# A change to a kernel

A Trainium2 kernel in raw Bass. Each change is traced through the code before it is run; then its result is given, and at the end why.

## The inputs

From the reference program:

~~~python
kernel_name = 'mk_prb_d1_jaxref_r8_5bf8eb'
_drawn_inputs = setup_inputs
def setup_inputs(seed: int=0):
    np.random.seed(seed)
    _w = jnp.asarray
    def _L0_attn_setup():
        import jax, jax.numpy as jnp
        import numpy as np
        import math
        HIDDEN = 256
        NUM_HEADS = 16
        HEAD_SIZE = HIDDEN // NUM_HEADS
        BATCH = 2
        SEQ = 256
        key = jax.random.key(seed)
        k_x, k_wq, k_bq, k_wo, k_bo = jax.random.split(key, 5)
        scale_in = 1.0 / math.sqrt(HIDDEN)
        return {'x': jax.random.normal(k_x, (BATCH, SEQ, HIDDEN), dtype=jnp.float32), 'Wqkv': jax.random.normal(k_wq, (HIDDEN, 3 * HIDDEN), dtype=jnp.float32) * scale_in, 'bqkv': jax.random.normal(k_bq, (3 * HIDDEN,), dtype=jnp.float32) * 0.01, 'Wo': jax.random.normal(k_wo, (HIDDEN, HIDDEN), dtype=jnp.float32) * scale_in, 'bo': jax.random.normal(k_bo, (HIDDEN,), dtype=jnp.float32) * 0.01}
    _L0_attn_in = _L0_attn_setup()
    def _L0_ffn_setup():
        import jax, jax.numpy as jnp
        import numpy as np
        _FP8_DTYPE = jnp.float8_e4m3fn
        _FP8_MAX = 448.0
        key = jax.random.key(seed)
        k_x, k_w = jax.random.split(key)
        B, S, IN, OUT = (2, 1024, 256, 256)
        x = jax.random.normal(k_x, (B, S, IN), dtype=jnp.float32)
        w_f32 = jax.random.normal(k_w, (OUT, IN), dtype=jnp.float32) * 0.02
        weight = w_f32.astype(_FP8_DTYPE)
        weight_scale = jnp.asarray(1.5, dtype=jnp.float32)
        input_scale = jnp.asarray(0.75, dtype=jnp.bfloat16)
        return {'x': x, 'weight': weight, 'weight_scale': weight_scale, 'input_scale': input_scale}
    _L0_ffn_in = _L0_ffn_setup()
    _d = {'L0_attn_x': _L0_attn_in['x'], 'L0_attn_Wqkv': _L0_attn_in['Wqkv'], 'L0_attn_bqkv': _L0_attn_in['bqkv'], 'L0_attn_Wo': _L0_attn_in['Wo'], 'L0_attn_bo': _L0_attn_in['bo'], 'L0_ffn_weight': _L0_ffn_in['weight'], 'L0_ffn_weight_scale': _L0_ffn_in['weight_scale'], 'L0_ffn_input_scale': _L0_ffn_in['input_scale']}
    _x0 = _d['L0_attn_x']
    _d['L0_attn_x'] = jax.random.normal(jax.random.fold_in(jax.random.key(seed), 1), (8, 256, 256), dtype=_x0.dtype)
    del _x0
    return _d
def setup_inputs(seed=0):
    import zlib
    import numpy as np
    out = dict(_drawn_inputs(seed))
    spreads = {}
    factors = {'L0_attn_bqkv': 5.51, 'L0_attn_bo': 6.672}
    for name, (base, spread) in spreads.items():
        noise = np.random.default_rng([zlib.crc32(name.encode()), seed]).standard_normal(out[name].shape)
        drawn = base * np.exp(spread * noise) if base else spread * noise
        out[name] = jnp.asarray(drawn.astype(out[name].dtype))
    for name, factor in factors.items():
        out[name] = (out[name] * factor).astype(out[name].dtype)
    return out
~~~

## The kernel

This version passes the check below. Parts that the changes do not touch are left out, as marked.

~~~python
from contextlib import ExitStack
import concourse.bass as bass
from concourse import mybir
ALU = mybir.AluOpType
ACT = mybir.ActivationFunctionType
AX_X = mybir.AxisListType.X
BF16 = mybir.dt.bfloat16
FP16 = mybir.dt.float16
F32 = mybir.dt.float32
I32 = mybir.dt.int32
U8 = mybir.dt.uint8
U16 = mybir.dt.uint16
P = 128
B = 8
S = 256
D = 256
H = 16
HD = D // H
TB = S // P
KT = D // P
HALF = H // 2
SLOTS = 6
EPS = 1e-5
SCALE = HD ** -0.5
MASKED = -10000.0 / SCALE
FP8_MAX = 448.0
PARTS = 3
Q_ROWS = (0, 0, 1, 0, 1, 2)
K_ROWS = (0, 1, 0, 2, 1, 0)
BLOCKS = len(Q_ROWS)
PROD = HD * BLOCKS
STACKS = 3
FIXED_ROWS = 32
ROW_MAX = PROD
ROW_MASK = PROD + PARTS
MB = 5
MASK_ROWS = -(-P // MB)
K_SOFT = PROD + PARTS
K_MAX = ROW_MASK + MASK_ROWS
G = 2.0 ** 24
MASK_C = 16.0
NVC = HD + 1
USES = {
# ... lines 44 to 46 left out
EARLY = B - 2
USES_BEFORE = {"A": [("k", 0), ("k", 1)], "B": [("xT", 0), ("q", 0), ("xT", 1), ("q", 1), ("v", 0)]}
FIRST, LAST = -1, B + 1
class Step:
    def __init__(self, n):
        self.n, self.like, self.par = n, n, n % 2
    def has(self, off):
        return 0 <= self.like + off < B
    def uses(self, bank):
        uses = [(who, off) for who, off in USES[bank]
                if self.has(off) and (who, self.like + off) not in USES_BEFORE[bank]]
        if bank == "A" and self.like == EARLY + 1:
            uses.remove(("max_h1", 0))
        return uses
    def does(self, name):
        return name in [who for bank in "AB" for who, _ in self.uses(bank)]
    def use_before(self, bank, name):
        uses = self.uses(bank)
        at = [who for who, _ in uses].index(name)
        if at:
            return uses[at - 1][0], self.n + uses[at - 1][1]
        for back in range(1, self.like - FIRST + 1):
            uses = Step(self.n - back).uses(bank)
            if uses:
                return uses[-1][0], self.n - back + uses[-1][1]
        return USES_BEFORE[bank][-1]
def all_steps(eng, run):
    for n in range(FIRST, LAST + 1):
        run(Step(n))
def wait(eng, sem, value):
    if value > 0:
        eng.wait_ge(sem, value)
def build(nc, x, wqkv, bqkv, wo, bo, w8, w8_scale, in_scale, out):
    ctx = ExitStack()
    with ctx:
        def sb(name, shape, dt=F32):
            return ctx.enter_context(nc.sbuf_tensor(name, shape, dt))
        def psum(name, shape, dt=F32):
            return ctx.enter_context(nc.psum_tensor(name, shape, dt))
        def sem(name):
            return ctx.enter_context(nc.semaphore(name))
        ident = sb("ident", [P, P])
# ... lines 89 to 91 left out
        fixed_q = sb("fixed_q", [FIXED_ROWS, TB, P], BF16)
        fixed_k = sb("fixed_k", [FIXED_ROWS, TB, P], BF16)
# ... lines 94 to 110 left out
        w8T = sb("w8T", [P, KT, D], BF16)
# ... lines 112 to 114 left out
        inv_in_scale = sb("inv_in_scale", [P, 1])
        ffn_scale = sb("ffn_scale", [P, 1])
        NT = B * TB
        x_all = sb("x_all", [P, NT, D])
        stats = sb("stats", [P, NT, 6])
        mean_var = sb("mean_var", [P, NT, 2])
        var_eps = sb("var_eps", [P, NT])
        std = sb("std", [P, NT])
        rstd0 = sb("rstd0", [P, NT])
        rstd_sq = sb("rstd_sq", [P, NT])
        rstd_e = sb("rstd_e", [P, NT])
        rstd_f = sb("rstd_f", [P, NT])
        rstd = sb("rstd", [P, NT])
# ... lines 128 to 137 left out
        q_stack = sb("q_stack", [P, STACKS, H, S], BF16)
        k_stack = sb("k_stack", [P, STACKS, H, S], BF16)
# ... lines 140 to 157 left out
        ps1 = psum("ps1", [P, 1024])
        ps2 = psum("ps2", [P, 1024])
        pso = psum("pso", [P, 2, 2, S])
        bank = {"A": psum("bankA", [P, 512]), "B": psum("bankB", [P, 512])}
        x_landed = [sem(f"x{g}_landed") for g in range(3)]
        w_landed, bqk_landed, ffn_landed = sem("w_landed"), sem("bqk_landed"), sem("ffn_landed")
        wv_landed, proj_landed = sem("wv_landed"), sem("proj_landed")
        floor_ready = sem("floor_ready")
        const_ready, pool_chain = sem("const_ready"), sem("pool_chain")
        w_ordered = sem("w_ordered")
        init_dve = sem("init_dve")
        bqk_ready, bqk_mm, bqk_col_ready = sem("bqk_ready"), sem("bqk_mm"), sem("bqk_col_ready")
        v_ones_ready = sem("v_ones_ready")
        bias_mm, bv_T_ready, out_bias_ready = sem("bias_mm"), sem("bv_T_ready"), sem("out_bias_ready")
        std_ready = sem("std_ready")
        dve_chain, w8_mm, w8T_ready = sem("dve_chain"), sem("w8_mm"), sem("w8T_ready")
# ... lines 174 to 177 left out
        part2_ready, split_ready = sem("part2_ready"), sem("split_ready")
# ... lines 179 to 195 left out
                "suffix": (masked_ready, 2, 2),
                "o0": (norm_step, 6, 1), "o1": (norm_step, 6, 4),
                "norm_o0": (oT_ready, 2, 1), "norm_o1": (oT_ready, 2, 2),
                "ffn": (y1_ready, 1, 1), "proj": (y_ready, 1, 1)}
        FIXED_DMAS = 2
        BLOCK_DMAS = 2 * BLOCKS
        WARM_UP = 18
        NEG = 4
        CONSTS = 3
        X_GROUPS = ((0, TB), (TB, 2 * TB), (2 * TB, B * TB))
        def stack_full(b):
            turns = b // STACKS
            return 16 * (FIXED_DMAS + BLOCK_DMAS * (turns + 1) + turns)
        def split(eng, b, par, qk):
            j = "qk".index(qk)
            pt, r = parts[qk], rest[qk]
            wait(eng, rest_ready, 2 * b + j + 1)
            eng.tensor_scalar(pt[:, par, 1], r[:], 1.0, 1.0, ALU.mult, ALU.mult).then_inc(part2_ready, 1)
            wait(eng, part2_ready, 2 * b + j + 1)
            for k in range(KT):
                ins = eng.tensor_tensor(pt[:, par, 2, k], r[:, k], pt[:, par, 1, k], ALU.subtract)
            ins.then_inc(split_ready, 1)
        def upper(words):
            return words.bitcast(BF16)[..., 1::2]
        def neg_cols(half, t):
            return upper(neg[:, half, t].rearrange("p r h -> p (r h)"))
# ... lines 222 to 224 left out
        def _(sp):
            def load_x(g):
                lo, hi = X_GROUPS[g]
                sp.dma_start(x_all[:, lo:hi, :], x_tok[:, lo:hi, :]).then_inc(x_landed[g], 16)
            def fixed_in_stack(i):
                for dst, rows in ((k_stack, fixed_k), (q_stack, fixed_q)):
                    sp.dma_start(dst[ROW_MAX:ROW_MAX + FIXED_ROWS, i],
                                 rows[:].rearrange("r t p -> r (t p)").unsqueeze(1).to_broadcast([FIXED_ROWS, H, S])
                                 ).then_inc(stack_landed[i], 16)
# ... lines 234 to 243 left out
            for t, src in ((in_scale_bf[:], in_scale.partition_broadcast(P)),
                           (w8_scale_f[:], w8_scale.partition_broadcast(P)),
                           (w8_raw[:], w8.bitcast(U8).rearrange("(k p) n -> p k n", p=P))):
                sp.dma_start(t, src).then_inc(ffn_landed, 16)
            sp.dma_start(wqkv_sb[:, :, 2 * D:], w_in[:, :, 2 * D:]).then_inc(wv_landed, 16)
            sp.dma_start(bv_all[:], bqkv[2 * D:3 * D].partition_broadcast(P)).then_inc(wv_landed, 16)
            load_x(2)
            sp.dma_start(bo_all[:], bo.partition_broadcast(P)).then_inc(proj_landed, 16)
            sp.dma_start(wo_sb[:], wo.rearrange("(k p) n -> p k n", p=P)).then_inc(proj_landed, 16)
            sp.wait_ge(const_ready, 2)
            def blocks(b, qk, part):
                stack = (q_stack, k_stack)["qk".index(qk)]
                for i, held in enumerate((Q_ROWS, K_ROWS)["qk".index(qk)]):
                    if held == part:
                        sp.dma_start(stack[i:PROD:BLOCKS, b % STACKS].rearrange("d (h o) t -> d h (o t)", o=2),
                                     parts[qk][:, b % 2, part].rearrange("p o t -> p (o t)")
                                     ).then_inc(stack_landed[b % STACKS], 16)
            def to_stack(b):
                if b >= STACKS:
                    sp.wait_ge(ph2_mm, SLOTS * (b - STACKS + 1))
                    sp.dma_start(q_stack[ROW_MAX:ROW_MASK, b % STACKS],
                                 fixed_q[0:PARTS].rearrange("r t p -> r (t p)").unsqueeze(1).to_broadcast([PARTS, H, S])
                                 ).then_inc(stack_landed[b % STACKS], 16)
                for j, qk in enumerate("qk"):
                    sp.wait_ge(part1_ready, 2 * b + j + 1)
                    blocks(b, qk, 0)
                for j, qk in enumerate("qk"):
                    sp.wait_ge(part2_ready, 2 * b + j + 1)
                    blocks(b, qk, 1)
                    sp.wait_ge(split_ready, 2 * b + j + 1)
                    blocks(b, qk, 2)
            def max_to_stack(b, par, half):
                wait(sp, max_rows_ready, 2 * b + half + 1)
                sp.dma_start(q_stack[ROW_MAX:ROW_MASK, b % STACKS, HALF * half:HALF * half + HALF, :],
                             max_rows[:, half, :]).then_inc(max_landed[half], 16)
# ... lines 279 to 288 left out
                if st.does("xT"):
                    to_stack(n + 2)
                if st.has(1):
                    max_to_stack(n + 1, 1 - p, 0)
            fixed_in_stack(0)
            to_stack(0)
            fixed_in_stack(1)
            to_stack(1)
            fixed_in_stack(2)
            all_steps(sp, run)
            for par in range(2):
                sp.wait_ge(out_landed[par], 16 + 16 * B // 2)
        @block.gpsimd
        def _(pool):
            steps = [0]
            def link(ins):
                steps[0] += 1
                ins.then_inc(pool_chain, 1)
                pool.wait_ge(pool_chain, steps[0])
# ... lines 308 to 312 left out
            link(pool.affine_select(out=ident[:], in_=ident[:], compare_op=ALU.not_equal, fill=1.0,
                                    base=0, pattern=[[-1, P]], channel_multiplier=1))
            pool.tensor_copy(ident_bf[:], ident[:]).then_inc(const_ready, 1)
            link(pool.memset(fixed_k[0:PARTS], 1.0))
            link(pool.affine_select(out=fixed_q[:], in_=fixed_q[:], compare_op=ALU.is_ge, fill=G,
                                    base=MB * PARTS, pattern=[[0, TB], [1, P]], channel_multiplier=-MB))
            for j in range(MB):
# ... lines 320 to 324 left out
                if j < MB - 1:
                    link(ins)
            ins.then_inc(const_ready, 1)
            pool.affine_select(out=later[:], in_=later[:], compare_op=ALU.is_gt, fill=0.0,
                               base=0, pattern=[[-1, P]], channel_multiplier=1).then_inc(const_ready, 1)
            link(pool.memset(neg_floor[:], -MASKED))
            pool.affine_select(out=neg_floor[:, TB - 1], in_=neg_floor[:, TB - 1], compare_op=ALU.not_equal,
# ... lines 332 to 350 left out
            def round_x(b, par):
                wait(pool, quant_dve, 4 * b + 4)
                for k in range(KT):
                    ins = pool.tensor_tensor(x_sum[:, k], x_clip[:, par, k], x_big[:, par, k], ALU.add)
                ins.then_inc(quant_pool, 1)
                wait(pool, quant_pool, 2 * b + 1)
                wait(pool, ffn_mm, b - 1)
                for k in range(KT):
                    ins = pool.tensor_tensor(xq[:, par, k], x_sum[:, k], x_big[:, par, k], ALU.subtract)
                ins.then_inc(quant_pool, 1)
            def residual(b):
                wait(pool, y1_ready, b)
                for t in range(TB):
                    ins = pool.tensor_tensor(xb[:, t], x_all[:, TB * b + t, :], out_bias[:], ALU.add)
                ins.then_inc(xb_ready, 1)
            def run(st):
# ... lines 367 to 383 left out
                    causal(n, 5)
                if st.like == 0:
                    residual(1)
            pool.wait_ge(split_ready, 2)
            for qk in "qk":
                split(pool, 1, 1, qk)
            round_x(0, 0)
            pool.wait_ge(out_bias_ready, 1)
            for g in range(3):
                pool.wait_ge(x_landed[g], 16)
            residual(0)
            all_steps(pool, run)
        @block.scalar
        def _(act):
            def square_roots(g):
                lo, hi = X_GROUPS[g]
                act.wait_ge(init_dve, 2 * g + 1)
                act.activation(std[:, lo:hi], var_eps[:, lo:hi], ACT.Sqrt).then_inc(std_ready, 1)
            def exponentials(st, b, i):
                c = SLOTS * b + i
                act.wait_ge(ph2_mm, c + 1)
                wait(act, pv_mm, c - SLOTS + 1)
                ps = ps1 if st.like == B - 1 and i % 2 else ps2
                act.activation(probs[:, i, :], ps[:], ACT.Exp, scale=SCALE).then_inc(exp_done, 1)
            def part1(b, par, qk, bk):
                j = "qk".index(qk)
                act.wait_ge((q_mm, k_mm)[j], b + 1)
                if b >= 2:
                    act.wait_ge(stack_landed[(b - 2) % STACKS], stack_full(b - 2))
                for half in range(2):
                    ins = act.activation(parts[qk][:, par, 0, half, :], bank[bk][:, half * S:half * S + S],
                                         ACT.Identity, bias=bqk_col[:, 2 * half + j:2 * half + j + 1])
                ins.then_inc(part1_ready, 1)
            def values_out(b, par):
                act.wait_ge(v_mm, b + 1)
                wait(act, pv_mm, SLOTS * (b - 1))
                wait(act, suffix_mm, b - 1)
                act.activation(v_sb[:, par, :, :, 0:HD], bank["B"][:].rearrange("p (t h d) -> p t h d", t=TB, h=H),
                               ACT.Copy).then_inc(v_ready, 1)
            def o_out(b, half):
                c = 2 * b + half
                act.wait_ge(pv_mm, SLOTS * b + 3 * half + 3)
                wait(act, o_mm, c - 1)
                act.activation(o_raw[:, half], pso[:, half], ACT.Copy).then_inc(o_raw_ready, 1)
            def oT_out(st, b, half, bk):
                c = 2 * b + half
                act.wait_ge(oT_mm, c + 1)
                wait(act, proj_mm, b - 1)
                src = (ps1[:, 512:512 + S], ps2[:, 0:S])[half] if st.like == B else bank[bk][:, 0:S]
                act.activation(oT[:, 1 - st.par, half], src, ACT.Copy).then_inc(oT_ready, 1)
            def max_out(b, par, half, bk):
                c = 2 * b + half
                act.wait_ge(neg_step, NEG * c + NEG)
                wait(act, masked_ready, 2 * (b - 1))
                act.activation(e_sb[:, par, :, HALF * half:HALF * half + HALF], e_arg[:, half], ACT.Exp,
                               scale=SCALE).then_inc(e_ready, 1)
                act.wait_ge(max_mm, c + 1)
                wait(act, max_landed[half], 16 * b)
                src = bank[bk].ap() if bk else ps1[:]
                act.activation(max_rows[:, half, :], src.bitcast(BF16)[0:PARTS * HALF, 0:S],
                               ACT.Copy).then_inc(max_rows_ready, 1)
            def xT_out(b, par):
                act.wait_ge(xT_mm, b + 1)
                wait(act, v_mm, b - 1)
                wait(act, quant_dve, 4 * (b - 2) + 1)
                act.activation(xT[:, par], bank["B"][:].rearrange("p (k s) -> p k s", k=KT), ACT.Copy).then_inc(xT_ready, 1)
            def no_next_batch(st):
                n = st.n
                exponentials(st, n, 0)
                exponentials(st, n, 1)
                o_out(n - 1, 1)
                oT_out(st, n - 1, 0, "A")
                for i in range(2, SLOTS):
                    exponentials(st, n, i)
                o_out(n, 0)
                oT_out(st, n - 1, 1, "A")
            def run(st):
# ... lines 461 to 481 left out
                if st.has(0):
                    exponentials(st, n, 3)
                if st.does("v"):
                    values_out(n + 1, 1 - p)
                if st.has(0):
                    o_out(n, 0)
                if st.has(1):
                    max_out(n + 1, 1 - p, 0, "B")
                if st.has(0):
                    exponentials(st, n, 4)
                if st.has(-1):
                    oT_out(st, n - 1, 1, "A")
                if st.has(0) and st.has(1):
# ... lines 495 to 508 left out
                    square_roots(1)
                    act.wait_ge(bqk_col_ready, 1)
                part1(b, b, "q", "B")
                part1(b, b, "k", "A")
            act.wait_ge(v_ones_ready, 1)
            values_out(0, 0)
            square_roots(2)
            all_steps(act, run)
        @block.vector
        def _(dve):
            steps = [0]
            def link(ins, s=dve_chain):
                steps[0] += 1
                ins.then_inc(s, 1)
                dve.wait_ge(s, steps[0])
            def moments(lo, hi):
                for t in range(lo, hi):
                    ins = dve.bn_stats(stats[:, t, :], x_all[:, t, :])
                return ins
            def variances(g):
                lo, hi = X_GROUPS[g]
                for t in range(lo, hi):
                    ins = dve.bn_aggr(mean_var[:, t, :], stats[:, t, :])
                link(ins)
                dve.tensor_scalar(var_eps[:, lo:hi], mean_var[:, lo:hi, 1], EPS, None, ALU.add).then_inc(init_dve, 1)
            def inverse_std(g):
                lo, hi = X_GROUPS[g]
                dve.wait_ge(std_ready, g + 1)
                link(dve.reciprocal(rstd0[:, lo:hi], std[:, lo:hi]))
                link(dve.tensor_tensor(rstd_sq[:, lo:hi], rstd0[:, lo:hi], rstd0[:, lo:hi], ALU.mult))
                link(dve.tensor_tensor(rstd_e[:, lo:hi], rstd_sq[:, lo:hi], var_eps[:, lo:hi], ALU.mult))
                link(dve.tensor_scalar(rstd_f[:, lo:hi], rstd_e[:, lo:hi], -0.5, 1.5, ALU.mult, ALU.add))
                dve.tensor_tensor(rstd[:, lo:hi], rstd0[:, lo:hi], rstd_f[:, lo:hi], ALU.mult).then_inc(init_dve, 1)
                dve.wait_ge(init_dve, 2 * g + 2)
            def normalise(b, par):
                wait(dve, xT_mm, b - 1)
                for t in range(TB):
                    i = TB * b + t
                    ins = dve.tensor_scalar(xn[:, par, t, :], x_all[:, i, :],
                                            mean_var[:, i, 0:1], rstd[:, i:i + 1],
                                            ALU.subtract, ALU.mult)
                ins.then_inc(xn_ready, 1)
            def scales():
                dve.wait_ge(ffn_landed, 3 * 16)
                link(dve.tensor_copy(in_scale_f[:], in_scale_bf[:]))
                dve.tensor_tensor(ffn_scale[:], in_scale_f[:], w8_scale_f[:], ALU.mult)
                link(dve.reciprocal(inv_in_scale[:], in_scale_f[:]))
            def fp8_weight_fields():
                link(dve.tensor_copy(w8_wide[:], w8_raw[:]))
                dve.tensor_scalar(w8_mag[:], w8_wide[:], 0x7F, 7, ALU.bitwise_and, ALU.logical_shift_left)
                link(dve.tensor_scalar(w8_sign[:], w8_wide[:], 0x80, 8, ALU.bitwise_and, ALU.logical_shift_left))
            def fp8_weight():
                link(dve.tensor_tensor(w8_bits[:], w8_mag[:], w8_sign[:], ALU.bitwise_or))
                dve.tensor_scalar(w8_bf[:], w8_bits[:].bitcast(FP16), 256.0, None, ALU.mult).then_inc(w8_ready, 1)
            def clip_x(b, par):
                dve.wait_ge(xT_ready, b + 1)
                dve.tensor_scalar(x_over[:], xT[:, par], inv_in_scale[:, 0:1], FP8_MAX,
                                  ALU.mult, ALU.min).then_inc(quant_dve, 1)
                dve.wait_ge(quant_dve, 4 * b + 1)
                wait(dve, quant_pool, 2 * (b - 1))
                dve.tensor_scalar(x_clip[:, par], x_over[:], -FP8_MAX, None, ALU.max).then_inc(quant_dve, 1)
            def magnitude_x(b, par):
                dve.wait_ge(quant_dve, 4 * b + 2)
                dve.tensor_scalar(x_exp[:].bitcast(I32), x_clip[:, par].bitcast(I32), 0x7F800000, None,
                                  ALU.bitwise_and).then_inc(quant_dve, 1)
                dve.wait_ge(quant_dve, 4 * b + 3)
                dve.tensor_scalar(x_big[:, par], x_exp[:], 2.0 ** -6, 1.5 * 2.0 ** 20, ALU.max, ALU.mult).then_inc(quant_dve, 1)
            def maxima(st, b, i):
                half, j = i // 3, i % 3
                dve.wait_ge(ph1_mm, SLOTS * b + i + 1)
                ps = ps2 if st.like == FIRST and i % 2 else ps1
                if j == 0:
                    src, dst = ps[:].rearrange("p (h s) -> p h s", h=HALF), row_max[:, half, 0, :]
                else:
                    src, dst = ps[:].rearrange("p (h s) -> p h s", h=4), row_max[:, half, 1, 4 * j - 4:4 * j]
                dve.tensor_reduce(dst, src, AX_X, ALU.max).then_inc(max_done, 1)
            def negate_and_split(b, half):
                c = 2 * b + half
                at = NEG * c
                dve.wait_ge(max_done, SLOTS * b + 3 * half + 3)
                wait(dve, e_ready, c - 1)
                wait(dve, max_mm, c - 1)
                dve.scalar_tensor_tensor(out=neg[:, half, :, 0, :], in0=row_max[:, half], scalar=-1.0,
                                         in1=neg_floor[:], op0=ALU.mult, op1=ALU.min).then_inc(neg_step, 1)
                dve.wait_ge(neg_step, at + 1)
                dve.tensor_tensor(neg[:, half, :, 1, :], neg[:, half, :, 0, :], upper(neg[:, half, :, 0, :]),
                                  ALU.subtract).then_inc(neg_step, 1)
                dve.tensor_scalar(e_arg[:, half], neg[:, half, :, 0, :], MASKED, 0.0, ALU.add, ALU.min).then_inc(neg_step, 1)
                dve.wait_ge(neg_step, at + 2)
                dve.tensor_tensor(neg[:, half, :, 2, :], neg[:, half, :, 1, :], upper(neg[:, half, :, 1, :]),
                                  ALU.subtract).then_inc(neg_step, 1)
            def rest1(b, par, qk, bk):
                j = "qk".index(qk)
                dve.wait_ge(part1_ready, 2 * b + j + 1)
                wait(dve, split_ready, 2 * (b - 1) + j + 1)
                for half in range(2):
                    ins = dve.scalar_tensor_tensor(out=rest[qk][:, half, :], in0=bank[bk][:, half * S:half * S + S],
                                                   scalar=bqk_col[:, 2 * half + j:2 * half + j + 1],
                                                   in1=parts[qk][:, par, 0, half, :], op0=ALU.add, op1=ALU.subtract)
                ins.then_inc(rest_ready, 1)
            def masked_part(b, par):
                dve.wait_ge(e_ready, 2 * b + 2)
                wait(dve, norm_step, 3 * (2 * b - 1) + 1)
                dve.tensor_tensor(o_masked[:, :, :, HD], e_sb[:, par], masked_keys[:].unsqueeze(2).to_broadcast([P, TB, H]),
                                  ALU.mult).then_inc(masked_ready, 1)
                dve.wait_ge(suffix_mm, b + 1)
                dve.tensor_tensor(o_masked[:].rearrange("p t h d -> p (t h) d")[:, :, 0:HD],
                                  bank["B"][:].rearrange("p (h d) -> p h d", d=HD),
                                  e_sb[:, par].rearrange("p t h -> p (t h)").unsqueeze(2).to_broadcast([P, TB * H, HD]),
                                  ALU.mult).then_inc(masked_ready, 1)
            def sum_o(st, b, half, bk):
                c = 2 * b + half
                dve.wait_ge(o_mm, c + 1)
                dve.wait_ge(masked_ready, 2 * b + 2)
                src = ps1[:, 0:512] if st.like == B else bank[bk][:]
                dve.tensor_tensor(o_sum[:, half].rearrange("p (t h) d -> p t h d", t=TB),
                                  src.rearrange("p (t h d) -> p t h d", t=TB, h=HALF)[:, :, :, 0:NVC],
                                  o_masked[:, :, HALF * half:HALF * half + HALF, :], ALU.add).then_inc(norm_step, 1)
            def divide_o(b, half):
                c = 2 * b + half
                dve.wait_ge(norm_step, 3 * c + 1)
                dve.reciprocal(o_den[:, half, :], o_sum[:, half, :, HD]).then_inc(norm_step, 1)
                dve.wait_ge(norm_step, 3 * c + 2)
                wait(dve, oT_mm, c - 1)
                dve.tensor_tensor(o_tok[:, half].rearrange("p t (h d) -> p (t h) d", d=HD), o_sum[:, half, :, 0:HD],
                                  o_den[:, half].unsqueeze(2).to_broadcast([P, H, HD]),
                                  ALU.mult).then_inc(norm_step, 1)
            def add_up(st, b, par):
                dve.wait_ge(proj_mm, b + 1)
                wait(dve, out_landed[par], 8 * (b - par) + 16)
                src = pso[:, 0] if st.like == B + 1 else bank["A"][:].rearrange("p (t d) -> p t d", t=TB)
                dve.tensor_tensor(y[:, par], src, y1[:, par], ALU.add).then_inc(y_ready, 1)
            def run(st):
# ... lines 642 to 646 left out
                if st.has(1):
                    maxima(st, n + 1, 0)
                if st.does("max_h1"):
                    negate_and_split(n, 1)
                if st.has(1):
                    maxima(st, n + 1, 1)
                if st.like == FIRST:
                    dve.wait_ge(w8_mm, 1)
                    dve.tensor_copy(w8T[:], pso[:, 0, 1].bitcast(BF16).rearrange("p (k o) -> p k o", k=KT)).then_inc(w8T_ready, 1)
                    magnitude_x(0, 0)
                if st.has(1) and FIRST < st.like < EARLY:
                    clip_x(n + 1, 1 - p)
                if st.has(1):
                    maxima(st, n + 1, 2)
                if st.does("xT"):
                    rest1(n + 2, p, "q", "B")
# ... lines 663 to 678 left out
                if st.has(0):
                    dve.wait_ge(ffn_mm, n + 1)
                    dve.wait_ge(xb_ready, n + 1)
                    dve.scalar_tensor_tensor(out=y1[:, p], in0=bank["A"][:].rearrange("p (t d) -> p t d", t=TB),
                                             scalar=ffn_scale[:, 0:1], in1=xb[:], op0=ALU.mult, op1=ALU.add).then_inc(y1_ready, 1)
                if st.has(1):
                    maxima(st, n + 1, 4)
                if st.has(0):
                    masked_part(n, p)
                if st.like == FIRST:
                    dve.wait_ge(bias_mm, 2)
                    dve.wait_ge(proj_landed, 2 * 16)
                    dve.tensor_tensor(out_bias[:], pso[:, 1, 0], bo_all[:], ALU.add).then_inc(out_bias_ready, 1)
                if st.has(1):
                    maxima(st, n + 1, 5)
                if st.like == FIRST:
                    inverse_std(2)
                    normalise(2, 0)
                if st.like == EARLY:
                    negate_and_split(n + 1, 1)
                if st.has(0):
                    sum_o(st, n, 0, "B")
                    divide_o(n, 0)
            for g in range(2):
                dve.wait_ge(x_landed[g], 16)
                link(moments(*X_GROUPS[g]))
                variances(g)
# ... lines 706 to 710 left out
                                    bqk_row[:].rearrange("m (h d) -> m d h", d=HD)).then_inc(bqk_ready, 1)
            dve.wait_ge(bqk_mm, 1)
            dve.tensor_copy(bqk_col[:], ps1[:, 0:2 * KT]).then_inc(bqk_col_ready, 1)
            scales()
            fp8_weight_fields()
            dve.wait_ge(bqk_col_ready, 1)
            at, last = X_GROUPS[2]
            rest1(0, 0, "q", "B")
            split(dve, 0, 0, "q")
            rest1(0, 0, "k", "A")
            split(dve, 0, 0, "k")
            dve.wait_ge(x_landed[2], 16)
            moments(at, at + 5)
            rest1(1, 1, "q", "B")
            moments(at + 5, at + 8)
            rest1(1, 1, "k", "A")
            fp8_weight()
            dve.wait_ge(bias_mm, 1)
            dve.tensor_copy(bv_T[:], pso[:, 0, 0].rearrange("p (k m) -> p k m", k=KT)).then_inc(bv_T_ready, 1)
            link(moments(at + 8, last))
            variances(2)
            dve.wait_ge(const_ready, CONSTS)
            link(dve.tensor_reduce(row_number[:], later[:], AX_X, ALU.add))
            for t in range(TB):
                ins = dve.tensor_scalar(masked_keys[:, t:t + 1], row_number[:], -1.0, float(S - 1 - P * t), ALU.mult, ALU.add)
            link(ins)
            dve.wait_ge(floor_ready, 1)
            clip_x(0, 0)
            all_steps(dve, run)
        @block.tensor
        def _(pe):
            def take(st, bk, name):
                if st is None:
                    before = taken[bk][-1] if taken[bk] else None
                    taken[bk].append((name, sum(who == name for who, _ in taken[bk])))
                else:
                    before = st.use_before(bk, name)
                if before:
                    who, b = before
                    s, per_batch, count = read[who]
                    pe.wait_ge(s, per_batch * b + count)
                return bank[bk]
            taken = {"A": [], "B": []}
            def phase1(st, b, par, i):
# ... lines 755 to 758 left out
                    wait(pe, max_done, c - 1)
                else:
                    ps = ps1
                    wait(pe, max_done, c)
                if i == 0:
                    pe.wait_ge(stack_landed[b % STACKS], stack_full(b))
                if j == 0:
                    for h in range(HALF):
                        hh = HALF * half + h
                        mm = pe.matmul(ps[:, h * P:h * P + P], q_stack[0:K_MAX, b % STACKS, hh, 0:P],
                                       k_stack[0:K_MAX, b % STACKS, hh, 0:P], start=True, stop=True)
                else:
                    for h in range(4):
# ... lines 772 to 824 left out
            def transpose_x(st, b, par):
                pe.wait_ge(xn_ready, b + 1)
                dst = take(st, "B", "xT")
                for k in range(KT):
                    for t in range(TB):
                        mm = pe.transpose(dst[:, k * S + t * P:k * S + t * P + P], xn[:, par, t, k * P:k * P + P], ident[:])
                mm.then_inc(xT_mm, 1)
            def project_qk(st, b, par, qk, bk):
                j = "qk".index(qk)
                pe.wait_ge(xT_ready, b + 1)
                dst = take(st, bk, qk)
                for m in range(KT):
                    for k in range(KT):
                        col = j * D + m * P
                        mm = pe.matmul(dst[:, m * S:m * S + S], wqk_sb[:, k, col:col + P], xT[:, par, k, :],
                                       start=(k == 0), stop=(k == KT - 1))
                mm.then_inc((q_mm, k_mm)[j], 1)
            def tokens_by(dst, lhsT, rhs):
                for t in range(TB):
                    for k in range(KT):
                        mm = pe.matmul(dst[:, t * D:t * D + D], lhsT[:, k, t * P:t * P + P], rhs[:, k, :],
                                       start=(k == 0), stop=(k == KT - 1))
                return mm
            def project_v(st, b, par):
                pe.wait_ge(xT_ready, b + 1)
                tokens_by(take(st, "B", "v"), xT[:, par], wqkv_sb[:, :, 2 * D:]).then_inc(v_mm, 1)
            def transpose_max(st, b, half, bk):
                pe.wait_ge(neg_step, NEG * (2 * b + half) + NEG)
                dst = take(st, bk, f"max_h{half}").ap().bitcast(BF16)
                for t in range(TB):
                    mm = pe.transpose(dst[0:PARTS * HALF, t * P:t * P + P],
                                      neg_cols(half, t), ident_bf[:])
                mm.then_inc(max_mm, 1)
            def suffix(st, b, par):
                pe.wait_ge(v_ready, b + 1)
                dst = take(st, "B", "suffix")
                w = H * HD
                pe.matmul(dst[:, 0:w], later[:], v_sb[:, par, 0, :, 0:HD], start=True, stop=False)
                pe.matmul(dst[:, 0:w], ones[:], v_sb[:, par, 1, :, 0:HD], start=False, stop=True)
                pe.matmul(dst[:, w:2 * w], later[:], v_sb[:, par, 1, :, 0:HD], start=True, stop=True).then_inc(suffix_mm, 1)
            def transpose_o(st, b, half, bk):
                pe.wait_ge(o_raw_ready, 2 * b + half + 1)
                dst = ps1[:, 0:512] if st.like == B else take(st, bk, f"o{half}")
                for t in range(TB):
                    for g in range(2):
                        at = (2 * t + g) * P
                        mm = pe.transpose(dst[:, at:at + P], o_raw[:, half, g, t * P:t * P + P], ident[:])
                mm.then_inc(o_mm, 1)
            def transpose_norm_o(st, b, half):
                pe.wait_ge(norm_step, 3 * (2 * b + half) + 3)
                dst = (ps1[:, 512:1024], ps2[:, 0:512])[half] if st.like == B else take(st, "A", f"norm_o{half}")
                for t in range(TB):
                    mm = pe.transpose(dst[:, t * P:t * P + P], o_tok[:, half, t, :], ident[:])
                mm.then_inc(oT_mm, 1)
# ... lines 879 to 891 left out
            def transpose_max_early(b):
                pe.wait_ge(neg_step, NEG * (2 * b + 1) + NEG)
                dst = ps1[:].bitcast(BF16)
                for t in range(TB):
                    mm = pe.transpose(dst[0:PARTS * HALF, t * P:t * P + P],
                                      neg_cols(1, t), ident_bf[:])
                mm.then_inc(max_mm, 1)
            def bias_product():
                pe.wait_ge(bv_T_ready, 1)
                pe.wait_ge(proj_landed, 2 * 16)
                for k in range(KT):
                    mm = pe.matmul(pso[:, 1, 0], bv_T[:, k], wo_sb[:, k], start=(k == 0), stop=(k == KT - 1))
                mm.then_inc(bias_mm, 1)
            pe.wait_ge(const_ready, 1)
            for _ in range(WARM_UP):
                pe.transpose(ps1[:, 0:P], ident[:], ident[:])
            transpose_x(None, 0, 0)
            pe.wait_ge(bqk_ready, 1)
            pe.transpose(ps1[:, 0:2 * KT], bqk_ordered[:], ident[0:2 * KT, 0:2 * KT]).then_inc(bqk_mm, 1)
            pe.wait_ge(w_ordered, 1)
            for b in range(2):
                if b > 0:
# ... lines 914 to 923 left out
            for k in range(KT):
                for o in range(KT):
                    mm = pe.transpose(pso[:, 0, 1].bitcast(BF16)[:, k * D + o * P:k * D + o * P + P], w8_bf[:, o, k * P:k * P + P], ident_bf[:])
            mm.then_inc(w8_mm, 1)
            pe.wait_ge(const_ready, CONSTS)
            def last_step(st):
                n, p = st.n, st.par
                before = Step(n - 1)
                project_o(before, n - 2, 0)
                values(st, n - 1, 1 - p, SLOTS - 1)
                transpose_norm_o(st, n - 1, 0)
                transpose_o(st, n - 1, 1, None)
                project_o(before, n - 2, 1)
                project_o(st, n - 1, 0)
                transpose_norm_o(st, n - 1, 1)
                project_o(st, n - 1, 1)
# ... lines 940 to 1017 left out
_INS = ["L0_attn_x", "L0_attn_Wqkv", "L0_attn_bqkv", "L0_attn_Wo", "L0_attn_bo", "L0_ffn_weight",
        "L0_ffn_weight_scale", "L0_ffn_input_scale"]
def kernel(**inputs):
# ... lines 1021 to 1026 left out
    for name in _INS:
        a = _np.ascontiguousarray(inputs[name])
        arrays[f"in_{name}_dram"] = a
        args.append(nc.dram_tensor(f"in_{name}_dram", a.shape, _mybir.dt.from_np(a.dtype), kind="ExternalInput").ap())
    args.append(nc.dram_tensor("out_0_dram", (B, S, D), _mybir.dt.float32, kind="ExternalOutput").ap())
# ... lines 1032 to 1035 left out
~~~

## The check

Each version is built for the chip and then run in the instruction-level simulator with its race detector on. The run must end, and the outputs must be finite and agree with the reference within bounds. A version can fail by a data race, a semaphore race, a deadlock, NaN or inf, wrong values, a read of memory that it has not written, or a refusal by the build. The simulator fills memory that was never written with NaN and refuses most reads of bytes that still belong to an earlier tile.

## Change 1, to the kernel above

~~~diff
--- before.py
+++ after.py
@@ -25,6 +25,7 @@
 MASKED = -10000.0 / SCALE
 FP8_MAX = 448.0
 PARTS = 3
+ACT_TILES = (5 * TB, B * TB)
 Q_ROWS = (0, 0, 1, 0, 1, 2)
 K_ROWS = (0, 1, 0, 2, 1, 0)
 BLOCKS = len(Q_ROWS)
@@ -118,6 +119,9 @@
         x_all = sb("x_all", [P, NT, D])
         stats = sb("stats", [P, NT, 6])
         mean_var = sb("mean_var", [P, NT, 2])
+        act_mean = sb("act_mean", [P, NT])
+        act_sum = sb("act_sum", [P, NT])
+        act_out = sb("act_out", [P, NT - ACT_TILES[0], D])
         var_eps = sb("var_eps", [P, NT])
         std = sb("std", [P, NT])
         rstd0 = sb("rstd0", [P, NT])
@@ -163,6 +167,8 @@
         w_landed, bqk_landed, ffn_landed = sem("w_landed"), sem("bqk_landed"), sem("ffn_landed")
         wv_landed, proj_landed = sem("wv_landed"), sem("proj_landed")
         floor_ready = sem("floor_ready")
+        fixed_k_copied, fixed_q_copied = sem("fixed_k_copied"), sem("fixed_q_copied")
+        act_means, act_squares, act_moments = sem("act_means"), sem("act_squares"), sem("act_moments")
         const_ready, pool_chain = sem("const_ready"), sem("pool_chain")
         w_ordered = sem("w_ordered")
         init_dve = sem("init_dve")
@@ -199,13 +205,14 @@
                 "ffn": (y1_ready, 1, 1), "proj": (y_ready, 1, 1)}
         FIXED_DMAS = 2
         BLOCK_DMAS = 2 * BLOCKS
-        WARM_UP = 18
+        WARM_UP = 13
         NEG = 4
         CONSTS = 3
-        X_GROUPS = ((0, TB), (TB, 2 * TB), (2 * TB, B * TB))
+        X_GROUPS = ((0, TB), (TB, 3 * TB), (3 * TB, B * TB))
         def stack_full(b):
             turns = b // STACKS
-            return 16 * (FIXED_DMAS + BLOCK_DMAS * (turns + 1) + turns)
+            fixed = 0 if b % STACKS == 1 else FIXED_DMAS
+            return 16 * (fixed + BLOCK_DMAS * (turns + 1) + turns)
         def split(eng, b, par, qk):
             j = "qk".index(qk)
             pt, r = parts[qk], rest[qk]
@@ -247,7 +254,6 @@
                 sp.dma_start(t, src).then_inc(ffn_landed, 16)
             sp.dma_start(wqkv_sb[:, :, 2 * D:], w_in[:, :, 2 * D:]).then_inc(wv_landed, 16)
             sp.dma_start(bv_all[:], bqkv[2 * D:3 * D].partition_broadcast(P)).then_inc(wv_landed, 16)
-            load_x(2)
             sp.dma_start(bo_all[:], bo.partition_broadcast(P)).then_inc(proj_landed, 16)
             sp.dma_start(wo_sb[:], wo.rearrange("(k p) n -> p k n", p=P)).then_inc(proj_landed, 16)
             sp.wait_ge(const_ready, 2)
@@ -292,7 +298,7 @@
                     max_to_stack(n + 1, 1 - p, 0)
             fixed_in_stack(0)
             to_stack(0)
-            fixed_in_stack(1)
+            load_x(2)
             to_stack(1)
             fixed_in_stack(2)
             all_steps(sp, run)
@@ -387,10 +393,16 @@
             pool.wait_ge(split_ready, 2)
             for qk in "qk":
                 split(pool, 1, 1, qk)
+            pool.wait_ge(split_ready, 4)
+            for h in range(0, H, 4):
+                ins = pool.tensor_copy(k_stack[ROW_MAX:ROW_MAX + FIXED_ROWS, 1, h:h + 4],
+                                       fixed_k[:].rearrange("r t p -> r (t p)").unsqueeze(1).to_broadcast([FIXED_ROWS, 4, S]))
+            ins.then_inc(fixed_k_copied, 1)
+            pool.wait_ge(fixed_k_copied, 1)
             round_x(0, 0)
             pool.wait_ge(out_bias_ready, 1)
-            for g in range(3):
-                pool.wait_ge(x_landed[g], 16)
+            pool.wait_ge(x_landed[0], 16)
+            pool.wait_ge(x_landed[1], 16)
             residual(0)
             all_steps(pool, run)
         @block.scalar
@@ -431,17 +443,33 @@
                 wait(act, proj_mm, b - 1)
                 src = (ps1[:, 512:512 + S], ps2[:, 0:S])[half] if st.like == B else bank[bk][:, 0:S]
                 act.activation(oT[:, 1 - st.par, half], src, ACT.Copy).then_inc(oT_ready, 1)
-            def max_out(b, par, half, bk):
+            def floor_out(b, par, half):
                 c = 2 * b + half
                 act.wait_ge(neg_step, NEG * c + NEG)
                 wait(act, masked_ready, 2 * (b - 1))
                 act.activation(e_sb[:, par, :, HALF * half:HALF * half + HALF], e_arg[:, half], ACT.Exp,
                                scale=SCALE).then_inc(e_ready, 1)
+            def rows_out(b, half, bk):
+                c = 2 * b + half
                 act.wait_ge(max_mm, c + 1)
                 wait(act, max_landed[half], 16 * b)
                 src = bank[bk].ap() if bk else ps1[:]
                 act.activation(max_rows[:, half, :], src.bitcast(BF16)[0:PARTS * HALF, 0:S],
                                ACT.Copy).then_inc(max_rows_ready, 1)
+            def max_out(b, par, half, bk):
+                floor_out(b, par, half)
+                rows_out(b, half, bk)
+            def moments():
+                act.wait_ge(x_landed[2], 16)
+                for t in range(*ACT_TILES):
+                    ins = act.activation(act_out[:, t - ACT_TILES[0]], x_all[:, t, :], ACT.Copy, scale=-1.0 / D,
+                                         accum_out=act_mean[:, t:t + 1])
+                ins.then_inc(act_means, 1)
+                act.wait_ge(act_means, 1)
+                for t in range(*ACT_TILES):
+                    ins = act.activation(act_out[:, t - ACT_TILES[0]], x_all[:, t, :], ACT.Square, bias=act_mean[:, t:t + 1],
+                                         accum_out=act_sum[:, t:t + 1])
+                ins.then_inc(act_squares, 1)
             def xT_out(b, par):
                 act.wait_ge(xT_mm, b + 1)
                 wait(act, v_mm, b - 1)
@@ -485,7 +513,12 @@
                     values_out(n + 1, 1 - p)
                 if st.has(0):
                     o_out(n, 0)
-                if st.has(1):
+                if st.like == FIRST:
+                    rows_out(0, 0, "B")
+                    moments()
+                    square_roots(2)
+                    floor_out(0, 0, 0)
+                elif st.has(1):
                     max_out(n + 1, 1 - p, 0, "B")
                 if st.has(0):
                     exponentials(st, n, 4)
@@ -512,7 +545,12 @@
                 part1(b, b, "k", "A")
             act.wait_ge(v_ones_ready, 1)
             values_out(0, 0)
-            square_roots(2)
+            act.wait_ge(const_ready, 2)
+            for h in range(0, H, 4):
+                ins = act.activation(q_stack[ROW_MAX:ROW_MAX + FIXED_ROWS, 1, h:h + 4],
+                                     fixed_q[:].rearrange("r t p -> r (t p)").unsqueeze(1).to_broadcast([FIXED_ROWS, 4, S]),
+                                     ACT.Copy)
+            ins.then_inc(fixed_q_copied, 1)
             all_steps(act, run)
         @block.vector
         def _(dve):
@@ -525,11 +563,21 @@
                 for t in range(lo, hi):
                     ins = dve.bn_stats(stats[:, t, :], x_all[:, t, :])
                 return ins
+            def aggregate(lo, hi):
+                for t in range(lo, hi):
+                    ins = dve.bn_aggr(mean_var[:, t, :], stats[:, t, :])
+                return ins
+            def from_act(lo, hi):
+                dve.wait_ge(act_squares, 1)
+                dve.tensor_scalar(mean_var[:, lo:hi, 0], act_mean[:, lo:hi], -1.0, None, ALU.mult)
+                link(dve.tensor_scalar(mean_var[:, lo:hi, 1], act_sum[:, lo:hi], 1.0 / D, None, ALU.mult))
             def variances(g):
                 lo, hi = X_GROUPS[g]
-                for t in range(lo, hi):
-                    ins = dve.bn_aggr(mean_var[:, t, :], stats[:, t, :])
-                link(ins)
+                if g < 2:
+                    link(aggregate(lo, hi))
+                else:
+                    link(aggregate(lo, ACT_TILES[0]))
+                    from_act(*ACT_TILES)
                 dve.tensor_scalar(var_eps[:, lo:hi], mean_var[:, lo:hi, 1], EPS, None, ALU.add).then_inc(init_dve, 1)
             def inverse_std(g):
                 lo, hi = X_GROUPS[g]
@@ -650,10 +698,6 @@
                     negate_and_split(n, 1)
                 if st.has(1):
                     maxima(st, n + 1, 1)
-                if st.like == FIRST:
-                    dve.wait_ge(w8_mm, 1)
-                    dve.tensor_copy(w8T[:], pso[:, 0, 1].bitcast(BF16).rearrange("p (k o) -> p k o", k=KT)).then_inc(w8T_ready, 1)
-                    magnitude_x(0, 0)
                 if st.has(1) and FIRST < st.like < EARLY:
                     clip_x(n + 1, 1 - p)
                 if st.has(1):
@@ -683,17 +727,21 @@
                                              scalar=ffn_scale[:, 0:1], in1=xb[:], op0=ALU.mult, op1=ALU.add).then_inc(y1_ready, 1)
                 if st.has(1):
                     maxima(st, n + 1, 4)
+                if st.like == 0:
+                    inverse_std(2)
                 if st.has(0):
                     masked_part(n, p)
                 if st.like == FIRST:
                     dve.wait_ge(bias_mm, 2)
                     dve.wait_ge(proj_landed, 2 * 16)
                     dve.tensor_tensor(out_bias[:], pso[:, 1, 0], bo_all[:], ALU.add).then_inc(out_bias_ready, 1)
+                    dve.wait_ge(x_landed[2], 16)
+                    link(moments(X_GROUPS[2][0], ACT_TILES[0]))
                 if st.has(1):
                     maxima(st, n + 1, 5)
                 if st.like == FIRST:
-                    inverse_std(2)
                     normalise(2, 0)
+                    variances(2)
                 if st.like == EARLY:
                     negate_and_split(n + 1, 1)
                 if st.has(0):
@@ -714,28 +762,25 @@
             scales()
             fp8_weight_fields()
             dve.wait_ge(bqk_col_ready, 1)
-            at, last = X_GROUPS[2]
             rest1(0, 0, "q", "B")
             split(dve, 0, 0, "q")
             rest1(0, 0, "k", "A")
             split(dve, 0, 0, "k")
-            dve.wait_ge(x_landed[2], 16)
-            moments(at, at + 5)
+            clip_x(0, 0)
             rest1(1, 1, "q", "B")
-            moments(at + 5, at + 8)
+            fp8_weight()
             rest1(1, 1, "k", "A")
-            fp8_weight()
+            magnitude_x(0, 0)
             dve.wait_ge(bias_mm, 1)
             dve.tensor_copy(bv_T[:], pso[:, 0, 0].rearrange("p (k m) -> p k m", k=KT)).then_inc(bv_T_ready, 1)
-            link(moments(at + 8, last))
-            variances(2)
             dve.wait_ge(const_ready, CONSTS)
             link(dve.tensor_reduce(row_number[:], later[:], AX_X, ALU.add))
             for t in range(TB):
                 ins = dve.tensor_scalar(masked_keys[:, t:t + 1], row_number[:], -1.0, float(S - 1 - P * t), ALU.mult, ALU.add)
             link(ins)
             dve.wait_ge(floor_ready, 1)
-            clip_x(0, 0)
+            dve.wait_ge(w8_mm, 1)
+            dve.tensor_copy(w8T[:], pso[:, 0, 1].bitcast(BF16).rearrange("p (k o) -> p k o", k=KT)).then_inc(w8T_ready, 1)
             all_steps(dve, run)
         @block.tensor
         def _(pe):
@@ -762,6 +807,9 @@
                     wait(pe, max_done, c)
                 if i == 0:
                     pe.wait_ge(stack_landed[b % STACKS], stack_full(b))
+                    if b == 1:
+                        pe.wait_ge(fixed_q_copied, 1)
+                        pe.wait_ge(fixed_k_copied, 1)
                 if j == 0:
                     for h in range(HALF):
                         hh = HALF * half + h
@@ -904,7 +952,7 @@
                 mm.then_inc(bias_mm, 1)
             pe.wait_ge(const_ready, 1)
             for _ in range(WARM_UP):
-                pe.transpose(ps1[:, 0:P], ident[:], ident[:])
+                pe.matmul(ps1[:, 0:P], ident[:], ident[:], start=True, stop=True)
             transpose_x(None, 0, 0)
             pe.wait_ge(bqk_ready, 1)
             pe.transpose(ps1[:, 0:2 * KT], bqk_ordered[:], ident[0:2 * KT, 0:2 * KT]).then_inc(bqk_mm, 1)
~~~

### Trace

1. The hunks, in order.
   - Constants: ACT_TILES = (10, 16).
   - SBUF: act_mean and act_sum [128,16], act_out [128,6,256], all fp32.
   - Semaphores: fixed_k_copied, fixed_q_copied, act_means, act_squares; act_moments is never used.
   - WARM_UP 13; X_GROUPS becomes (0,2), (2,6), (6,16); stack_full drops FIXED_DMAS for stack 1.
   - SP: load_x(2) moves behind to_stack(0); fixed_in_stack(1) goes.
   - Pool: wait on split_ready 4, copy of fixed_k into stack 1, wait on x_landed[2] removed.
   - ACT: max_out split in two, moments added, order altered at FIRST, square_roots(2) moved, fixed_q copied into stack 1.
   - DVE: w8T copy, clip_x(0,0) and magnitude_x(0,0) move to the prologue; statistics of group 2 move into FIRST; inverse_std(2) moves to step 0.
   - PE: two waits for b == 1; warm-up by matmul.

2. Does the count for stack 1 match? to_stack(1) issues 12 block DMAs on stack_landed[1]: 192. stack_full(1) = 16*(0+12+0) = 192. For b=4, turns=1: 12 more plus one fixed_q DMA give 400, and 16*(24+1) = 400. For b=7: 16*(36+2) = 608, again matching. Stacks 0 and 2 keep 2 fixed DMAs: 224. `part1` for b=3 waits for 192. The counts agree.

3. Are rows 96 to 127 of stack 1 filled before use? ROW_MAX = 16*6 = 96. ACT writes q_stack[96:128,1] in four pieces of [32,4,256], Pool the same in k_stack. The block DMAs write rows 0:96, disjoint. PE, before slot 0 of b=1, waits `fixed_q_copied` and `fixed_k_copied`; the inc sits on the last of four pieces of an in-order engine. K_MAX = 96+3+26 = 125 lies inside. Filled.

4. Can max_to_stack(1) or to_stack(4) race the ACT write at rows 96:99? max_to_stack(1) waits for max_rows_ready, which follows rows_out, max_mm, neg_step, max_done and phase 1 of b=1, itself behind fixed_q_copied. to_stack(4) waits ph2_mm 12, later still. Both are ordered.

5. Are the sources complete? ACT waits const_ready 2, raised by the last fixed-row instruction. Pool reads fixed_k on its own queue without waiting on const_ready. The Trainium skill warns that consecutive Pool instructions are no barrier between cores, and here cores 0 and 1 wrote while the output is at 96. However, `link(pool.memset(neg_floor[:], -MASKED))` comes after the fixed rows and waits for its completion; each core takes instructions in FIFO order, so its completion on all cores covers the earlier writes. That link closes it.

6. Are the copies legal? Both engines may use SBUF; 32 partitions starting at 96, source at 0, bf16 both, three-dimensional patterns. G = 2^24 and ones are exact in bf16. The Trainium skill does not say that input and output must start on the same partition; for Vector it even models differing start quadrants. A small residue stays for Pool.

7. Is `pool.wait_ge(split_ready, 4)` ambiguous? DVE gives 2, Pool's split(1) gives 2. Every later split is issued by Pool itself, behind this wait in its program order, so no later split can substitute. It terminates on Pool's own instructions.

8. x_all and the moved load. SP reaches load_x(2) after to_stack(0), whose waits are part1, part2 and split of batch 0, none needing tiles 6 and up. Readers: DVE moments waits x_landed[2] in FIRST; ACT moments waits it. Pool lost its wait: residual(3) reads tiles 6 and 7, but waits `y1_ready` 3, and DVE issues y1 only after its own x_landed[2] wait. residual(1) and residual(2) read tiles 2 to 5, in group 1, which Pool still awaits. Ordered.

9. Moments on ACT. Tiles 10..15: Copy with scale -1/256, accumulated, gives minus the mean; `act.wait_ge(act_means, 1)` covers all six. Square with that bias and its sum gives sum((x-mean)^2). act_out is rewritten only after the wait. from_act negates the mean and scales by 1/256: population variance, as bn_aggr gives. DVE waits act_squares first; the link on the second tensor_scalar covers the first. aggregate(6,10) reads stats tiles 6..9, written by linked moments(6,10). stats 10..15 are not read by the printed lines. Every tile 6..15 gets both fields.

10. Does FIRST deadlock? ACT: rows_out(0,0) needs max_mm 1, from PE after neg_step 4; moments needs x_landed[2]; square_roots(2) needs init_dve 5. DVE: maxima up to 5 need phase 1 of b=0; normalise(2,0) needs xT_mm 1; variances(2) needs act_squares, which ACT raises before it blocks; then init_dve goes 4 to 5. The half-0 negation is in unprinted lines; its e_ready wait for c=0 is none. For c=1 it waits e_ready 0, also none; c=2 needs 1, given by floor_out. No cycle. ACT then gives std_ready 3, and inverse_std(2) in step 0 awaits exactly that.

11. Is rows_out before floor_out harmful? max_mm already implies neg_step 4 for that half. e_arg and neg survive until DVE's e_ready and max_mm waits. No hazard.

12. normalise by batch. normalise(2,0) reads tiles 4 and 5, now in group 1, whose rstd comes from inverse_std(1), still in the prologue presumably in lines 706 to 710. normalise(3) needs rstd 6 and 7, written by inverse_std(2) in step 0 after maxima(·,4). Does normalise(3) come earlier in program order? Its call lies in lines left out of `run`. If it stands in step 0 ahead of that point, unwritten rstd would be read; if in step 1, all is ordered. xT of 3 is first needed in step 1, so the late place is consistent, but the printed lines do not decide it.

13. DVE prologue. clip_x(0,0) waits xT_ready 1, uses inv_in_scale (linked), raises quant_dve to 2; magnitude_x raises it to 4; round_x(0,0) waits 4. Removed from FIRST, so no double count. fp8_weight follows linked fields. `w8_mm` 1 is now awaited before the steps: PE's w8 transposes precede its own steps and need w8_ready and earlier DVE results; DVE has issued fp8_weight, rest1(1) and bv_T by then. No cycle appears. The bank shared by pso[:,0,0] and pso[:,0,1]: w8_ready already preceded the bv_T copy in DVE order, so that relation is unchanged; PE's wait is in unprinted lines. w8T is copied earlier than before, ahead of any later write of that bank.

14. Warm-up: thirteen fp32 matmuls of ident into ps1[:,0:128], start and stop set, ident guarded by const_ready 1; the later bqk transpose is on the same in-order PE. Legal.

15. Space: growth is 6144 + 128 bytes a partition; no total can be formed from the printed declarations.

16. Weighing: no printed line gives a certain fault. The riskiest new access is Pool's and ACT's write of stack 1, closed by the two PE waits at b == 1. The open point is normalise(3) against inverse_std(2), and secondarily the shifted-partition Pool copy. The forecast is a pass.

Verdict before the run: it passes the check (chance of passing: 73 in 100).

### Result

The version passed the check. It also gave the right result on a Trainium2 chip.

## Why change 1 passed

A near version failed with a data race:

~~~text
RaceCondition: Single-core race (core 0)
READ(stats) without proper synchronization with prior op WRITE(stats) which is DVE instruction #72, but this READ is only synchronized with DVE instructions through #69.
Prior Instruction I-1275 : DVE BNStats wait:S[x2_landed]>=16 out=[dt.float32@stats_set+36:[[96, 128], [1, 6]]] in=[dt.float32@x_all_set+1536:[[4096, 128], [1, 256]]] 
Current Instruction I-1284 : DVE BNStatsAggregate out=[dt.float32@mean_var_set+12:[[32, 128], [1, 2]]] in=[dt.float32@stats_set+36:[[96, 128], [1, 6]]] 
~~~

From that version to this one:

~~~diff
--- before.py
+++ after.py
@@ -737,5 +737,5 @@
                     dve.tensor_tensor(out_bias[:], pso[:, 1, 0], bo_all[:], ALU.add).then_inc(out_bias_ready, 1)
                     dve.wait_ge(x_landed[2], 16)
-                    moments(X_GROUPS[2][0], ACT_TILES[0])
+                    link(moments(X_GROUPS[2][0], ACT_TILES[0]))
                 if st.has(1):
                     maxima(st, n + 1, 5)
~~~

The most fragile move is the group 2 statistics. DVE's `bn_stats` for tiles 6 to 9 now sit in step FIRST, and `variances(2)` aggregates them a few instructions later. What keeps this right is `link(moments(X_GROUPS[2][0], ACT_TILES[0]))`: the last `bn_stats` increments `dve_chain` and DVE waits for it. VectorE is strict FIFO by the Trainium skill, so that covers all four tiles.

The near version has the same call without `link`. Its message names the pair: BNStats writing `stats_set+36` (36/6 = tile 6, input 1536/256 = 6) and BNStatsAggregate reading it into `mean_var_set+12` (12/2 = 6). The read is synchronized only through DVE #69, while the write is #72. The waits between, `ph1_mm` in `maxima` and `xT_mm` in `normalise`, concern PE, and evidently carry nothing as late as #72.

The starting kernel was protected by `link(moments(at + 8, last))`, which this change removes.

The rule that decides is the message's: a DVE read needs a wait covering the earlier DVE write, or an explicit drain between them. The skill agrees that a same-engine read-after-write needs a semaphore, though it measured one intervening DVE op as removing staleness. The near version has such ops, so harm on a chip there is unclear, and no chip run of it is shown. The passing version was right on the chip.

The trace in hindsight. Step 9 decided it: it notes that tiles 6..9 are "written by linked moments(6,10)" before `aggregate(6,10)`. It does not say that dropping the link would race, and step 16 ranks another access as riskiest.

Step 5 rests on a false contrast, "cores 0 and 1 wrote while the output is at 96": Q7 cores count from the operand's start partition, so 32 partitions from 96 are also cores 0 and 1.

Step 12 rested on left-out lines of `run`, and on "presumably" for `inverse_std(1)`; the pass settles for the simulator that `normalise(3)` does not read unwritten `rstd`. Step 13 left PE's wait to unprinted lines; the pass reports no conflict there. Step 1 is wrong that `clip_x(0,0)` moves to the prologue: the starting kernel already calls it there, just before `all_steps(dve, run)`, and it only moves earlier; what leaves FIRST for the prologue is the `w8T` copy and `magnitude_x(0, 0)`. The recounted values 192, 400, 608 and `init_dve` 4 to 5 hold.

To carry over. When a change moves `bn_stats` away from its `bn_aggr` and removes the linked call that covered it, check that a semaphore wait covering the last `bn_stats`, or an explicit drain, still stands before the first aggregate, even on the same engine.
